# A change to a kernel

A Trainium2 kernel in Tile for eight cores. Each change is traced through the code before it is run; then its result is given, and at the end why.

## The inputs

From the reference program:

~~~python
kernel_name = 'mk_early_fusion_d1_tok_img768_r4_4321bd'
~~~

The reference program's inputs, by name, type and shape, before any split over the cores:

~~~text
x: bfloat16 [4, 3, 64, 64]
txt: bfloat16 [4, 128, 192]
L0_tok_conv_w: bfloat16 [192, 3, 4, 4]
L0_tok_conv_b: bfloat16 [192]
L0_tok_k_w: bfloat16 [96, 192]
L0_tok_k_b: bfloat16 [96]
L0_tok_v_w: bfloat16 [96, 192]
L0_tok_v_b: bfloat16 [96]
L0_tok_q_w: bfloat16 [96, 192]
L0_tok_q_b: bfloat16 [96]
L0_tok_proj_w: bfloat16 [192, 96]
L0_tok_proj_b: bfloat16 [192]
L0_attn_Wqkv: bfloat16 [192, 576]
L0_attn_bqkv: bfloat16 [576]
L0_attn_Wb1: bfloat16 [192, 128]
L0_attn_Wb2: bfloat16 [128, 60]
L0_attn_temperature: bfloat16 [1]
L0_attn_Wproj: bfloat16 [192, 192]
L0_attn_bproj: bfloat16 [192]
L0_attn_ln_w: bfloat16 [192]
L0_attn_ln_b: bfloat16 [192]
L0_attn_mn_w: bfloat16 [16]
L0_attn_mn_b: bfloat16 [16]
L0_ffn_router_w: bfloat16 [8, 192]
L0_ffn_w1: bfloat16 [8, 512, 192]
L0_ffn_w2: bfloat16 [8, 192, 512]
~~~

## The kernel

This version passes the check below.

~~~python
from contextlib import ExitStack
import numpy as np
from concourse import bass, mybir
F32 = mybir.dt.float32
BF = mybir.dt.bfloat16
ALU = mybir.AluOpType
ACT = mybir.ActivationFunctionType
AX = mybir.AxisListType
GROUP = [list(range(8))]
EPS = 1e-5
def input_shard_spec():
    ab = ("core_a", "core_b")
    al = ("core_a", "core_b", "hbm")
    return {
        "x": (ab, None, None, None),
        "txt": (ab, None, None),
        "L0_ffn_w1": (al, None, None),
        "L0_ffn_w2": (al, None, None),
    }
def _tables():
    d = np.arange(192)
    blk = np.zeros((192, 12, 17), np.float32)
    blk[d, d // 16, :] = 1.0
    blk = blk.reshape(2, 96, 204).transpose(1, 0, 2).reshape(96, 408)
    m = np.arange(96)[:, None]
    n = np.arange(96)[None, :]
    neg = np.where(m <= n, 0.0, -1e30).astype(np.float32)
    p = np.arange(96)
    ev = ((p // 16) % 2 == 0).astype(np.float32)
    cst = np.zeros((96, 506), np.float32)
    cst[:, 0:408] = blk
    cst[:, 408:504] = neg
    cst[:, 504] = ev
    cst[:, 505] = 1.0 - ev
    return cst
def kernel(tc, ins, outs):
    nc = tc.nc
    import ml_dtypes
    out = outs[0]
    I = {k[3:] if k.startswith("L0_") else k: v[tuple([slice(None)] * len(v.shape))] for k, v in ins.items()}
    cst_np = _tables()
    cst_d = nc.inline_tensor(cst_np.astype(ml_dtypes.bfloat16), name="cst_tab")
    sel_np = np.stack([np.zeros((96, 408), np.float32), cst_np[:, 0:408]])
    sel_d = nc.inline_tensor(sel_np.astype(ml_dtypes.bfloat16), name="sel_tab")
    pid = nc.partition_id()
    r = pid % 2
    nosync = mybir.DependencyInfo(mybir.DependencyClass.NoSync, mybir.DependencyReason.DATA)
    group = {"load": None, "done": []}
    def table(name):
        p = nc.scalar.preload_act_table_set(name)
        for d in group["done"]:
            tc.add_manual_dep(p.ins, d.ins.name, nosync, reason="act table")
        group["load"], group["done"] = p, []
    def act(*a, **k):
        i = nc.scalar.activation(*a, **k)
        tc.add_manual_dep(i.ins, group["load"].ins.name, nosync, reason="act table")
        group["done"].append(i)
        return i
    with (
        ExitStack() as stack,
        tc.sbuf_pool(name="w", bufs=1) as wp,
        tc.sbuf_pool(name="a", bufs=1) as ap,
        tc.psum_pool(name="ps", bufs=6) as pp,
        tc.psum_pool(name="pw", bufs=2) as pq2,
    ):
        def ps(name, pool=pp):
            t = pool.tile([128, 512], F32, name=name, tag="ps" if pool is pp else "pw")
            return t
        def psb(name, pool=pp):
            t = pool.tile([128, 1024], BF, name=name, tag="ps" if pool is pp else "pw")
            return t
        mm = nc.tensor.matmul
        V = nc.vector
        A = nc.scalar
        qw = wp.tile([96, 2, 192], BF, name="qw")
        pw = wp.tile([96, 2, 96], BF, name="pw")
        cw = wp.tile([96, 2, 3, 4, 4], BF, name="cw")
        vw = wp.tile([96, 192], BF, name="vw")
        xp = wp.tile([12, 16, 16, 4], BF, name="xp")
        brow = wp.tile([1, 384], BF, name="brow")
        cb = wp.tile([96, 2], BF, name="cb")
        vb = wp.tile([96, 1], BF, name="vb")
        tx = wp.tile([96, 2, 192], BF, name="tx")
        wq = wp.tile([96, 2, 576], BF, name="wq")
        w1n = wp.tile([128, 4, 192], BF, name="w1n")
        w2n = wp.tile([96, 2, 512], BF, name="w2n")
        lw = wp.tile([96, 2], BF, name="lw")
        lb = wp.tile([96, 2, 97], BF, name="lb")
        bq = wp.tile([1, 576], BF, name="bq")
        wb1 = wp.tile([96, 2, 128], BF, name="wb1")
        wb2 = wp.tile([128, 12, 5], BF, name="wb2")
        cst = wp.tile([96, 506], BF, name="cst")
        mr = wp.tile([96, 408], BF, name="mr")
        tmp = wp.tile([96, 1], BF, name="tmp")
        wj = wp.tile([96, 2, 192], BF, name="wj")
        mw = wp.tile([96, 1], BF, name="mw")
        mb = wp.tile([96, 97], BF, name="mb")
        bj = wp.tile([1, 192], BF, name="bj")
        rw = wp.tile([8, 192], BF, name="rw")
        x = I["x"]
        def pc(src):
            return src.rearrange("(c p) -> p c", p=96)
        def pcd(src):
            return src.rearrange("(c p) d -> p c d", p=96)
        def xload(eng, c):
            eng.dma_start(
                out=xp[c * 4 : c * 4 + 4].rearrange("p g w s -> p g (w s)"),
                in_=x[0, c].rearrange("(g i) w -> i g w", i=4),
            )
        def rep6(src):
            return src.unsqueeze(0).unsqueeze(2).broadcast_to([6, 16, 1])
        K16 = float(np.sqrt(16.0 * EPS))
        ONE2 = 1.0019378662109375
        def ones(t):
            V.memset(t.bitcast(F32), ONE2)
        stack.enter_context(
            tc.manual_schedule(
                engines={mybir.EngineType.PE, mybir.EngineType.Activation, mybir.EngineType.DVE, mybir.EngineType.SP}
            )
        )
        table("natural_log_exp_and_others")
        ident = wp.tile([128, 128], BF, name="ident")
        nc.gpsimd.memset(ident[:], 0.0)
        nc.gpsimd.affine_select(
            out=ident[:],
            in_=ident[:],
            compare_op=ALU.not_equal,
            fill=1.0,
            base=0,
            pattern=[[-1, 128]],
            channel_multiplier=1,
        )
        cwp = wp.tile([96, 2, 4, 32], BF, name="cwp")
        P = wp.tile([128, 256], BF, name="P")
        oh = wp.tile([1, 128], BF, name="oh")
        oh96 = wp.tile([1, 97], BF, name="oh96")
        cbp = wp.tile([96, 2, 128], BF, name="cbp")
        vbp = wp.tile([96, 128], BF, name="vbp")
        kc = wp.tile([128, 4], F32, name="kc")
        Wp = wp.tile([97, 2, 576], BF, name="Wp")
        wvr = wp.tile([97, 2, 192], F32, name="wvr")
        wt = wp.tile([128, 1792], BF, name="wt")
        wall = wp.tile([128, 8, 1792], BF, name="wall")
        onef = wp.tile([1, 96], F32, name="onef")
        sm = ap.tile([96, 3], F32, name="sm")
        mvx = ap.tile([96, 2, 2], F32, name="mvx")
        mv = ap.tile([96, 3, 2], F32, name="mv")
        xnT = ap.tile([97, 2, 384], BF, name="xnT")
        gv = ap.tile([96, 4, 12, 17], BF, name="gv")
        oT = ap.tile([97, 2, 192], BF, name="oT")
        dm = wp.tile([128, 256], BF, name="dm")
        V.memset(dm[:], 0.0)
        V.memset(cwp[:], 0.0)
        ones(P[:])
        V.memset(oh[:], 0.0)
        V.memset(oh[:, 12:13], 1.0)
        V.memset(oh96[:], 0.0)
        V.memset(oh96[:, 96:97], 1.0)
        V.memset(lb[:], 0.0)
        ones(xnT[96:97, :, :].rearrange("p c n -> p (c n)"))
        ones(oT[96:97, :, :].rearrange("p c n -> p (c n)"))
        V.memset(mb[:], 0.0)
        V.memset(vbp[:], 0.0)
        V.memset(cbp[:], 0.0)
        V.memset(kc[:, 0:1], EPS)
        V.memset(kc[:, 1:2], EPS * EPS)
        V.memset(kc[:, 2:3], -1.0)
        V.memset(kc[:, 3:4], K16 * 1e-6)
        V.memset(onef[:], 1.0)
        V.memset(sm[:], 1.0)
        V.memset(mvx[:], 1.0)
        V.memset(mv[:], 1.0)
        V.memset(gv[:, :, :, 16], 1.0)
        V.memset(wvr[96:97, 1, :], 0.0)
        V.memset(wt[96:128, 0:1024], 0.0)
        def warm(n):
            if n:
                d = ps("dummy", pq2)
                for _ in range(n):
                    mm(d[:, 0:256], dm[:, 0:128], dm[:], start=True, stop=True)
        S, Q, G = nc.sync, nc.scalar, nc.gpsimd
        S.dma_start(out=qw[:, 0, :], in_=I["tok_q_w"][:, :])
        Q.dma_start(out=qw[:, 1, :], in_=I["tok_k_w"][:, :])
        S.dma_start(out=cw[:], in_=I["tok_conv_w"].rearrange("(c p) a i j -> p c a i j", p=96))
        xload(Q, 0)
        S.dma_start(out=brow[:, 0:96], in_=I["tok_q_b"].unsqueeze(0))
        Q.dma_start(out=brow[:, 96:192], in_=I["tok_k_b"].unsqueeze(0))
        xload(S, 1)
        xload(Q, 2)
        G.dma_start(out=cb[:], in_=pc(I["tok_conv_b"]))
        G.dma_start(out=pw[:], in_=pcd(I["tok_proj_w"]))
        G.dma_start(out=vw[:], in_=I["tok_v_w"][:, :])
        S.dma_start(out=brow[:, 192:384], in_=I["tok_proj_b"].unsqueeze(0))
        S.dma_start(out=vb[:], in_=pc(I["tok_v_b"]))
        S.dma_start(out=tx[:, 1, :], in_=I["txt"][0, 32:128, :])
        S.dma_start(out=tx[64:96, 0, :], in_=I["txt"][0, 0:32, :])
        S.dma_start(out=wq[:], in_=pcd(I["attn_Wqkv"]))
        S.dma_start(out=lb[:, :, 96], in_=pc(I["attn_ln_b"]))
        S.dma_start(out=lw[:], in_=pc(I["attn_ln_w"]))
        S.dma_start(out=w1n[:], in_=I["ffn_w1"][0].rearrange("(p t) h -> p t h", t=4))
        S.dma_start(out=w2n[:], in_=I["ffn_w2"][0].rearrange("(c p) i -> p c i", p=96))
        S.dma_start(out=bq[:], in_=I["attn_bqkv"].unsqueeze(0))
        S.dma_start(out=wb1[:], in_=pcd(I["attn_Wb1"]))
        S.dma_start(out=wb2[:], in_=I["attn_Wb2"].rearrange("p (h k) -> p h k", k=5))
        S.dma_start(out=tmp[:], in_=I["attn_temperature"].unsqueeze(0).broadcast_to([96, 1]))
        S.dma_start(out=cst[:], in_=cst_d[:, :])
        G.dma_start(out=mr[:], in_=sel_d[bass.ds(r, 1), :, :].rearrange("o p f -> (o p) f"))
        S.dma_start(out=wj[:], in_=pcd(I["attn_Wproj"]))
        S.dma_start(out=mw[:], in_=rep6(I["attn_mn_w"]))
        S.dma_start(out=mb[:, 96:97], in_=rep6(I["attn_mn_b"]))
        S.dma_start(out=bj[:], in_=I["attn_bproj"].unsqueeze(0))
        S.dma_start(out=rw[:], in_=I["ffn_router_w"][:, :])
        pt = psb("pt")
        ptv = pt[0:96, 0:384].rearrange("p (a d) -> p a d", d=96)
        warm(8)
        for k in range(2):
            for c in range(2):
                nc.tensor.transpose(ptv[:, 2 * c + k, :], qw[:, k, c * 96 : c * 96 + 96], ident[0:96, 0:96])
        wT = wp.tile([96, 4, 96], BF, name="wT")
        V.tensor_copy(wT[:], ptv)
        V.tensor_copy(cwp[:, :, :, 0:12].rearrange("p c j a -> p c a j"), cw[:].rearrange("p c a i j -> p c (a i) j"))
        cwv = [cwp[:, c].rearrange("p j a -> p (j a)") for c in range(2)]
        V.tensor_copy(cbp[:, :, 12:13], cb[:].unsqueeze(2))
        pq = ps("pq")
        warm(2)
        for c in range(2):
            mm(pq[:, 0:192], cwv[c], wT[:, 2 * c : 2 * c + 2, :], start=c == 0, stop=False)
        warm(2)
        for c in range(2):
            mm(pq[:, 0:192], cbp[:, c], wT[:, 2 * c : 2 * c + 2, :], start=False, stop=False)
        mm(pq[:, 0:192], oh[:], brow[:, 0:192], start=False, stop=True)
        pt2 = psb("pt2", pq2)
        for c in range(2):
            nc.tensor.transpose(pt2[0:96, c * 96 : c * 96 + 96], pw[:, c, :], ident[0:96, 0:96])
        def split(name, psum, eng):
            w = wp.tile([128, 2, 192], BF, name=name)
            eng(w[:, 0, :], psum)
            V.tensor_tensor(out=w[:, 1, :], in0=psum, in1=w[:, 0, :], op=ALU.subtract)
            return w
        for j, eng in enumerate((V.tensor_copy, A.copy, V.tensor_copy, A.copy)):
            eng(P[32 * j : 32 * j + 12, :].rearrange("p (g w) -> p g w", g=16), xp[:, :, :, j])
        wqk = split("wqk", pq[:, 0:192], A.copy)
        V.tensor_copy(cwp[:, :, 0, 12:13], cb[:].unsqueeze(2))
        V.tensor_copy(vbp[:, 12:13], vb[:])
        wTp = wp.tile([96, 192], BF, name="wTp")
        A.copy(wTp[:], pt2[0:96, 0:192])
        pqk = [ps("pqq"), ps("pqk")]
        for k in range(2):
            for s in range(2):
                mm(pqk[k][0:96, 0:256], wqk[:, s, k * 96 : k * 96 + 96], P[:], start=s == 0, stop=s == 1)
        pv = ps("pv", pq2)
        for c in range(2):
            mm(pv[0:96, c * 192 : c * 192 + 192], vw[:, c * 96 : c * 96 + 96], wTp[:], start=True, stop=True)
        qT = ap.tile([96, 2, 256], BF, name="qT")
        kT = ap.tile([96, 2, 256], BF, name="kT")
        sc = float(1.0 / np.sqrt(96.0))
        A.activation(qT[:, 0], pqk[0][0:96, 0:256], ACT.Copy, scale=sc)
        V.scalar_tensor_tensor(
            out=qT[:, 1], in0=pqk[0][0:96, 0:256], scalar=sc, in1=qT[:, 0], op0=ALU.mult, op1=ALU.subtract
        )
        A.copy(kT[:, 0], pqk[1][0:96, 0:256])
        V.tensor_tensor(out=kT[:, 1], in0=pqk[1][0:96, 0:256], in1=kT[:, 0], op=ALU.subtract)
        NT = [(0, 96), (96, 96), (192, 64)]
        ss_ = [ps(f"s{i}") for i in range(3)]
        nmx = ap.tile([96, 3], F32, name="nmx")
        Pm = ap.tile([96, 3, 256], BF, name="Pm")
        vpt = wp.tile([96, 2, 192], BF, name="vpt")
        for i, (n0, nn) in enumerate(NT):
            for k, (a, b) in enumerate(((0, 0), (1, 0), (0, 1))):
                mm(ss_[i][0:nn, 0:256], qT[:, a, n0 : n0 + nn], kT[:, b], start=k == 0, stop=k == 2)
            if i == 0:
                A.copy(vpt[:], pv[0:96, 0:384].rearrange("p (c d) -> p c d", c=2))
            V.tensor_reduce(nmx[0:nn, i : i + 1], ss_[i][0:nn, 0:256], axis=AX.X, op=ALU.max, negate=True)
            act(Pm[0:nn, i, :], ss_[i][0:nn, 0:256], ACT.Exp, bias=nmx[0:nn, i : i + 1], accum_out=sm[0:nn, i : i + 1])
        pvp = ps("pvp", pq2)
        for c in range(2):
            mm(pvp[:, 0:192], cwv[c], vpt[:, c, :], start=c == 0, stop=False)
        mm(pvp[:, 0:192], vbp[:], wTp[:], start=False, stop=False)
        mm(pvp[:, 0:192], oh[:], brow[:, 192:384], start=False, stop=True)
        x1 = ap.tile([96, 4, 192], BF, name="x1")
        xn = ap.tile([96, 4, 192], BF, name="xn")
        lwf = wp.tile([96, 2, 2], F32, name="lwf")
        wvp = split("wvp", pvp[:, 0:192], V.tensor_copy)
        def rstd2(name, var, n):
            lg = ap.tile([96, 2, n], F32, name=name + "l")
            act(lg[:, 0, :], var, ACT.Ln, bias=kc[0:96, 0:1])
            act(lg[:, 1, :], var, ACT.Ln, bias=kc[0:96, 1:2], scale=1.0 + EPS)
            rd = ap.tile([96, 2, n], F32, name=name + "r")
            act(rd[:], lg[:], ACT.Exp, scale=-0.5)
            return rd
        def xtext(kind, dst, eng=V):
            for p0, p1, a, i in TX:
                eng.tensor_scalar(
                    dst[p0:p1, i, :],
                    tx[p0:p1, a, :],
                    mvx[p0:p1, a, 0:1],
                    rdx[p0:p1, kind, a : a + 1],
                    op0=ALU.subtract,
                    op1=ALU.mult,
                )
        pas = [psb(f"pa{i}") for i in range(3)]
        def paT(i):
            n0, nn = NT[i]
            for m in range(2):
                nc.tensor.transpose(
                    pas[i][:, m * 96 : m * 96 + nn], Pm[0:nn, i, m * 128 : m * 128 + 128], ident[0:nn, 0:nn]
                )
        aT = ap.tile([128, 2, 256], BF, name="aT")
        def paC(i, eng):
            n0, nn = NT[i]
            eng(aT[:, :, n0 : n0 + nn], pas[i][:, 0:192].rearrange("p (m n) -> p m n", m=2)[:, :, 0:nn])
        pvv = ps("pvv")
        pbq = [ps("pbq", pq2), None]
        def bqrow(hh):
            lo, w = ((384, 192), (0, 384))[hh]
            for c in range(2):
                mm(pbq[hh][0:97, 0:w], lb[:, c, :], wq[:, c, lo : lo + w], start=c == 0, stop=False)
            mm(pbq[hh][0:97, 0:w], oh96[:], bq[:, lo : lo + w], start=False, stop=True)
        paT(0)
        paC(0, V.tensor_copy)
        bqrow(0)
        stx = ap.tile([96, 2, 6], F32, name="stx")
        TX = [(0, 96, 1, 3), (64, 96, 0, 2)]
        for p0, p1, a, i in TX:
            V.bn_stats(out=stx[p0:p1, a, :], in_=tx[p0:p1, a, :])
            V.bn_aggr(out=mvx[p0:p1, a, :], in_=stx[p0:p1, a, :])
        for s in range(2):
            for m in range(2):
                mm(
                    pvv[:, m * 192 : m * 192 + 192],
                    P[:, m * 128 : m * 128 + 128],
                    wvp[:, s, :],
                    start=s == 0 and m == 0,
                    stop=s == 1,
                    skip_group_check=True,
                )
        paT(1)
        paC(1, V.tensor_copy)
        paT(2)
        Vv = ap.tile([128, 2, 192], BF, name="Vv")
        A.copy(Vv[:], pvv[:, 0:384].rearrange("p (m d) -> p m d", m=2))
        paC(2, V.tensor_copy)
        rs = ap.tile([96, 3], F32, name="rs")
        rs2 = ap.tile([96, 3], F32, name="rs2")
        V.reciprocal(rs[:], sm[:])
        V.tensor_tensor(out=rs2[:], in0=rs[:], in1=rs[:], op=ALU.mult)
        rdx = rstd2("tx", mvx[:, :, 1], 2)
        A.activation(wvr[96:97, 0, :], pbq[0][96:97, 0:192], ACT.Copy, scale=0.5)
        h = ap.tile([96, 4, 192], F32, name="h")
        nc.gpsimd.memset(Wp[96:97, 1, 0:384], 1.0)
        nc.gpsimd.tensor_copy(lwf[:, 0, :], lw[:])
        nc.gpsimd.tensor_scalar(lwf[:, 1, :], lw[:], 0.5, None, op0=ALU.mult)
        for c in range(2):
            nc.gpsimd.tensor_scalar(wvr[0:96, c, :], wq[:, c, 384:576], lwf[:, 1, c : c + 1], None, op0=ALU.mult)
        for c in range(2):
            nc.gpsimd.tensor_scalar(Wp[0:96, c, 0:384], wq[:, c, 0:384], lwf[:, 0, c : c + 1], None, op0=ALU.mult)
        w2p = wp.tile([128, 4, 12], BF, name="w2p")
        for k, (s_, f_) in enumerate(((0, 0.25), (2, 0.25), (1, 0.5), (3, 0.5))):
            nc.gpsimd.tensor_scalar(w2p[:, k, :], wb2[:, :, s_], f_, None, op0=ALU.mult)
        tcl = wp.tile([96, 1], F32, name="tcl")
        nc.gpsimd.tensor_scalar(tcl[:], tmp[:], 0.1, 2.0, op0=ALU.max, op1=ALU.min)
        nc.gpsimd.tensor_scalar(tcl[:], tcl[:], 0.5, None, op0=ALU.mult)
        mskf = wp.tile([96, 2], F32, name="mskf")
        nc.gpsimd.tensor_copy(mskf[:], cst[:, 504:506])
        nc.gpsimd.tensor_copy(h[64:96, 2, :], tx[64:96, 0, :])
        nc.gpsimd.tensor_copy(h[:, 3, :], tx[:, 1, :])
        neg = wp.tile([96, 4, 96], BF, name="neg")
        msk = wp.tile([96, 4, 96], BF, name="msk")
        nc.gpsimd.tensor_copy(neg[:], cst[0:96, 408:504].unsqueeze(1).broadcast_to([96, 4, 96]))
        nc.gpsimd.tensor_scalar(msk[:], neg[:], -1.0, None, op0=ALU.is_ge)
        st = ap.tile([96, 3, 6], F32, name="st")
        us_ = [ps(f"u{i}") for i in range(3)]
        for i, (n0, nn) in enumerate(NT):
            for m in range(2):
                mm(us_[i][0:nn, 0:192], aT[:, m, n0 : n0 + nn], Vv[:, m, :], start=m == 0, stop=m == 1)
            V.bn_stats(out=st[0:nn, i, :], in_=us_[i][0:nn, 0:192])
            V.bn_aggr(out=mv[0:nn, i, :], in_=st[0:nn, i, :])
        def hcopy(i):
            n0, nn = NT[i]
            A.activation(h[0:nn, i, :], us_[i][0:nn, 0:192], ACT.Copy, scale=rs[0:nn, i : i + 1])
        pw1 = psb("pw1", pq2)
        for c in range(2):
            for t in range(4):
                nc.tensor.transpose(
                    pw1[0:96, c * 512 + t * 128 : c * 512 + t * 128 + 128], w1n[:, t, c * 96 : c * 96 + 96], ident[:]
                )
        pw2 = psb("pw2", pq2)
        w2v = w2n[:].rearrange("p c (i t) -> p c t i", t=4)
        for t in range(4):
            for c in range(2):
                nc.tensor.transpose(pw2[:, t * 192 + c * 96 : t * 192 + c * 96 + 96], w2v[:, c, t, :], ident[0:96, 0:96])
        pbq[1] = ps("pbq1")
        bqrow(1)
        hcopy(0)
        hcopy(1)
        vr = ap.tile([96, 3], F32, name="vr")
        V.tensor_tensor(out=vr[:], in0=mv[:, :, 1], in1=rs2[:], op=ALU.mult)
        rd = rstd2("im", vr[:], 3)
        table("exp_and_others")
        V.tensor_copy(wt[0:96, 0:1024], pw1[0:96, 0:1024])
        A.copy(wt[:, 1024:1792], pw2[:, 0:768])
        with tc.collective(replica_groups=GROUP, shared_outs=[wall[:]], sems=1) as cc:
            inc = cc.remote_dma_broadcast_einops(wall[:], wt[:], remote_sem=cc.sems[0], repeat="R p f -> S p R f")
            cc.wait_inc(cc.sems[0], inc, acquire=[wall[:]])
        sA = ap.tile([96, 2, 3], F32, name="sA")
        V.tensor_tensor(out=sA[:], in0=rd[:], in1=rs[:].unsqueeze(1).broadcast_to([96, 2, 3]), op=ALU.mult)
        nb = ap.tile([96, 3], F32, name="nb")
        xtext(0, x1)
        V.scalar_tensor_tensor(out=nb[:], in0=mv[:, :, 0], scalar=-1.0, in1=sA[:, 1, :], op0=ALU.mult, op1=ALU.mult)
        for i, (n0, nn) in enumerate(NT):
            V.tensor_scalar(
                x1[0:nn, i, :], us_[i][0:nn, 0:192], mv[0:nn, i, 0:1], sA[0:nn, 0, i : i + 1], op0=ALU.subtract, op1=ALU.mult
            )
        wm = wp.tile([97, 2, 12], F32, name="wm")
        wv = wvr[:].rearrange("p c (h e) -> p c h e", e=16)
        x1T = ap.tile([96, 2, 384], BF, name="x1T")
        px = [psb("px"), psb("px")]
        def pxT(k, src, i):
            for c in range(2):
                nc.tensor.transpose(
                    px[k][0:96, c * 384 + i * 96 : c * 384 + i * 96 + 96],
                    src[:, i, c * 96 : c * 96 + 96],
                    ident[0:96, 0:96],
                )
        warm(2)
        for i in (3, 0, 1, 2):
            pxT(0, x1, i)
        warm(2)
        V.tensor_copy(x1T[:].rearrange("p c n -> p (c n)"), px[0][0:96, 0:768])
        for i in range(2):
            A.activation(xn[:, i, :], us_[i][0:96, 0:192], ACT.Identity, scale=sA[:, 1, i : i + 1], bias=nb[:, i : i + 1])
        A.copy(Wp[96:97, 0, 0:384], pbq[1][96:97, 0:384])
        hcopy(2)
        pss = ps("pss")
        for c in range(2):
            mm(pss[:, 0:384], wb1[:, c, :], x1T[:, c, :], start=c == 0, stop=c == 1)
        n0, nn = NT[2]
        V.tensor_scalar(
            xn[0:nn, 2, :], us_[2][0:nn, 0:192], mv[0:nn, 2, 0:1], sA[0:nn, 1, 2:3], op0=ALU.subtract, op1=ALU.mult
        )
        xtext(1, xn, nc.gpsimd)
        V.tensor_reduce(wm[:], wv, axis=AX.X, op=ALU.add)
        nc.gpsimd.tensor_scalar(wm[:], wm[:], -1.0 / 16.0, None, op0=ALU.mult)
        for c in range(2):
            nc.gpsimd.tensor_tensor(
                out=Wp[:, c, 384:576].rearrange("p (h e) -> p h e", e=16),
                in0=wm[:, c].unsqueeze(2).broadcast_to([97, 12, 16]),
                in1=wv[:, c],
                op=ALU.add,
            )
        for i in (0, 1, 2, 3):
            pxT(1, xn, i)
        th = ap.tile([128, 384], BF, name="th")
        act(th[:], pss[:, 0:384], ACT.Tanh, scale=0.5)
        us = ap.tile([128, 384], BF, name="us")
        warm(3)
        V.tensor_copy(xnT[0:96].rearrange("p c n -> p (c n)"), px[1][0:96, 0:768])
        V.scalar_tensor_tensor(out=us[:], in0=th[:], scalar=1.0, in1=pss[:, 0:384], op0=ALU.add, op1=ALU.mult)
        own = xnT[:, :, bass.ds(r * 192, 192)]
        qf = ap.tile([96, 2, 192], BF, name="qf")
        kf = ap.tile([96, 2, 192], BF, name="kf")
        qp = ap.tile([96, 2, 2, 192], BF, name="qp")
        kn = ap.tile([96, 3, 192], BF, name="kn")
        vs = ap.tile([96, 4, 192], F32, name="vs")
        T = ap.tile([96, 4, 4, 12], F32, name="T")
        du = ap.tile([96, 4, 12], F32, name="du")
        def elu1(out_, src, shape, name):
            e = ap.tile(shape, BF, name=name)
            act(e[:], src, ACT.Exp, bias=kc[0:96, 2:3])
            V.scalar_tensor_tensor(out=out_, in0=e[:], scalar=1.0, in1=src, op0=ALU.min, op1=ALU.max)
        def qk(f, base):
            pk = ps("pk")
            for co in range(2):
                for ci in range(2):
                    mm(
                        pk[0:96, co * 192 : co * 192 + 192],
                        Wp[:, ci, base + co * 96 : base + co * 96 + 96],
                        own[:, ci, :],
                        start=ci == 0,
                        stop=ci == 1,
                    )
            return pk[0:96, 0:384].rearrange("p (c n) -> p c n", c=2)
        pkq = qk(qf, 0)
        ppm = ps("ppm")
        for i in range(4):
            mm(ppm[0:96, i * 48 : i * 48 + 48], us[:, i * 96 : i * 96 + 96], w2p[:], start=True, stop=True)
        elu1(qf[:], pkq, [96, 2, 192], "eq")
        act(T[:], ppm[0:96, 0:192].rearrange("p (i k h) -> p i k h", i=4, k=4), ACT.Tanh)
        pkk = qk(kf, 192)
        for s in range(2):
            nc.gpsimd.tensor_scalar(qp[:, :, s, :], qf[:], mskf[:, s : s + 1], None, op0=ALU.mult)
        V.tensor_tensor(out=du[:], in0=T[:, :, 2, :], in1=T[:, :, 3, :], op=ALU.subtract)
        elu1(kf[:], pkk, [96, 2, 192], "ek")
        for i in range(4):
            pkv = ps("pkv", pq2)
            lo = 192 if i < 3 else 384
            for c in range(2):
                mm(
                    pkv[0:96, lo - 192 : 384],
                    xnT[:, c, i * 96 : i * 96 + 96],
                    Wp[:, c, lo:576],
                    start=c == 0,
                    stop=c == 1,
                )
            if i < 3:
                elu1(kn[:, i, :], pkv[0:96, 0:192], [96, 192], f"en{i}")
            V.tensor_copy(vs[:, i, :], pkv[0:96, 192:384])
        am = ap.tile([96, 4, 12], F32, name="am")
        a0 = ap.tile([96, 4, 12], F32, name="a0")
        V.tensor_scalar(a0[:], T[:, :, 0, :], 1.0, None, op0=ALU.add)
        V.scalar_tensor_tensor(out=am[:], in0=T[:, :, 1, :], scalar=1.0, in1=a0[:], op0=ALU.add, op1=ALU.mult)
        table("silu_and_others")
        AT = ap.tile([96, 2, 3, 4, 96], BF, name="AT")
        def score(t, g, eng):
            pc_ = ps("pc")
            if eng == "A":
                mm(pc_[0:96, 0:384], ident[0:96, 0:96], neg[:], start=True, stop=False, skip_group_check=True)
            for c in range(2):
                mm(
                    pc_[0:96, c * 192 : c * 192 + 192],
                    kf[32 * g : 32 * g + 32, c, t * 96 : t * 96 + 96],
                    qp[32 * g : 32 * g + 32, c, :, t * 96 : t * 96 + 96],
                    start=eng != "A",
                    stop=eng != "A" or c == 1,
                    skip_group_check=True,
                )
            src = pc_[0:96, 0:384].rearrange("p (a n) -> p a n", a=4)
            if eng == "A":
                A.activation(AT[:, t, g], src, ACT.Relu)
            else:
                V.tensor_tensor(out=AT[:, t, g], in0=src, in1=msk[:], op=ALU.mult)
        yy = ap.tile([96, 4, 12], F32, name="yy")
        act(yy[:], du[:], ACT.Sin, scale=1.5707963)
        y2 = ap.tile([96, 4, 12], F32, name="y2")
        V.tensor_tensor(out=y2[:], in0=yy[:], in1=yy[:], op=ALU.mult)
        zz = ap.tile([96, 4, 12], F32, name="zz")
        V.scalar_tensor_tensor(out=zz[:], in0=y2[:], scalar=-0.5, in1=am[:], op0=ALU.add, op1=ALU.mult)
        score(0, 0, "A")
        score(0, 1, "V")
        t1 = ap.tile([96, 4, 12], F32, name="t1")
        act(t1[:], zz[:], ACT.Tanh, scale=-0.5)
        t2 = ap.tile([96, 4, 12], F32, name="t2")
        act(t2[:], t1[:], ACT.Tanh, scale=tcl[:, 0:1])
        score(0, 2, "A")
        for i in range(4):
            V.scalar_tensor_tensor(
                out=gv[:, i, :, 0:16],
                in0=t2[:, i, :].unsqueeze(2).broadcast_to([96, 12, 16]),
                scalar=3.0,
                in1=vs[:, i, :].rearrange("p (h e) -> p h e", e=16),
                op0=ALU.add,
                op1=ALU.mult,
            )
        score(1, 0, "A")
        score(1, 1, "V")
        score(1, 2, "A")
        table("natural_log_exp_and_others")
        pbj = ps("pbj", pq2)
        for c in range(2):
            mm(pbj[0:97, 0:192], mb[:], wj[:, c, :], start=c == 0, stop=False)
        mm(pbj[0:97, 0:192], oh96[:], bj[:], start=False, stop=True)
        wjp = wp.tile([97, 2, 192], BF, name="wjp")
        rT = wp.tile([96, 2, 8], BF, name="rT")
        prw = psb("prw", pq2)
        for c in range(2):
            nc.tensor.transpose(prw[0:96, c * 8 : c * 8 + 8], rw[:, c * 96 : c * 96 + 96], ident[0:8, 0:8])
        A.copy(wjp[96:97, 0, :], pbj[96:97, 0:192])
        A.copy(rT[:], prw[0:96, 0:16].rearrange("p (c e) -> p c e", c=2))
        gvf = gv[:].rearrange("p i h e -> p i (h e)")
        gvo = ap.tile([96, 2, 204], BF, name="gvo")
        V.tensor_copy(gvo[:], gvf[:, bass.ds(r * 2, 2), :])
        b0 = ap.tile([96, 2, 204], BF, name="b0")
        b1 = ap.tile([96, 2, 204], BF, name="b1")
        po = [ps("po0"), ps("po1")]
        for t in range(2):
            mm(po[t][0:96, 0:204], lb[:, 0, 0:96], cst[:, 0:204], start=True, stop=False, skip_group_check=True)
        pst = ps("pst")
        for c in range(2):
            for i in range(2):
                mm(pst[0:96, c * 204 : c * 204 + 204], kn[:, i, c * 96 : c * 96 + 96], gvf[:, i, :], start=i == 0, stop=i == 1)
        V.tensor_tensor(out=b0[:].rearrange("p c f -> p (c f)"), in0=pst[0:96, 0:408], in1=mr[:], op=ALU.mult)
        pst1 = ps("pst1")
        for c in range(2):
            mm(
                pst1[0:96, c * 204 : c * 204 + 204],
                kn[:, bass.ds(r * 2, 1), c * 96 : c * 96 + 96].rearrange("p o d -> p (o d)"),
                gvo[:, 0, :],
                start=True,
                stop=True,
            )
        V.tensor_tensor(out=b1[:].rearrange("p c f -> p (c f)"), in0=pst1[0:96, 0:408], in1=cst[0:96, 0:408], op=ALU.mult)
        for t in range(2):
            for g in range(3):
                for q_ in range(4):
                    hd = (q_ // 2) * 6 + 2 * g + q_ % 2
                    mm(
                        po[t][0:96, hd * 17 : hd * 17 + 17],
                        AT[:, t, g, q_, :],
                        gvo[:, t, hd * 17 : hd * 17 + 17],
                        start=False,
                        stop=False,
                        skip_group_check=True,
                    )
            bs = [b0] if t == 0 else [b0, b1]
            for b in bs:
                for c in range(2):
                    mm(
                        po[t][0:96, 0:204],
                        qf[:, c, t * 96 : t * 96 + 96],
                        b[:, c, :],
                        start=False,
                        stop=b is bs[-1] and c == 1,
                        skip_group_check=True,
                    )
        mwf = wp.tile([96, 1], F32, name="mwf")
        nc.gpsimd.tensor_copy(mwf[:], mw[:])
        nc.gpsimd.tensor_scalar(wjp[0:96], wj[:], mwf[:, 0:1], None, op0=ALU.mult)
        ho = ap.tile([96, 2, 192], F32, name="ho")
        nc.gpsimd.tensor_copy(ho[:], h[:, bass.ds(r * 2, 2), :])
        h2 = ap.tile([96, 2, 192], F32, name="h2")
        y = ap.tile([96, 2, 192], BF, name="y")
        yT = ap.tile([96, 2, 192], BF, name="yT")
        o = ap.tile([96, 2, 192], BF, name="o")
        pov = [po[t][0:96, 0:204].rearrange("p (h e) -> p h e", e=17) for t in range(2)]
        sq = ap.tile([96, 2, 12, 16], F32, name="sq")
        d2 = ap.tile([96, 2, 12], F32, name="d2")
        sn = ap.tile([96, 2, 12], F32, name="sn")
        rr = ap.tile([96, 2, 12], F32, name="rr")
        for t in range(2):
            A.activation(sq[:, t], pov[t][:, :, 0:16], ACT.Square)
            A.activation(d2[:, t], pov[t][:, :, 16], ACT.Square, scale=K16, bias=kc[0:96, 3:4])
            V.tensor_reduce(sn[:, t], sq[:, t], axis=AX.X, op=ALU.add)
            V.tensor_tensor(out=sn[:, t], in0=sn[:, t], in1=d2[:, t], op=ALU.add)
        warm(6)
        for t in range(2):
            act(rr[:, t], sn[:, t], ACT.Ln, scale=1.0 / 16.0)
            act(rr[:, t], rr[:, t], ACT.Exp, scale=-0.5)
            V.tensor_tensor(
                out=o[:, t, :].rearrange("p (h e) -> p h e", e=16),
                in0=pov[t][:, :, 0:16],
                in1=rr[:, t].unsqueeze(2).broadcast_to([96, 12, 16]),
                op=ALU.mult,
            )
        pot = [psb("pot0"), psb("pot1")]
        ph = [ps("ph0"), ps("ph1")]
        for t in range(2):
            for c in range(2):
                nc.tensor.transpose(pot[t][0:96, c * 96 : c * 96 + 96], o[:, t, c * 96 : c * 96 + 96], ident[0:96, 0:96])
            warm(2 - t)
            A.copy(oT[0:96, :, t * 96 : t * 96 + 96], pot[t][0:96, 0:192].rearrange("p (c n) -> p c n", c=2))
        mv2 = ap.tile([96, 2, 2], F32, name="mv2")
        st2 = ap.tile([96, 2, 6], F32, name="st2")
        r2 = ap.tile([96, 2], F32, name="r2")
        for t in range(2):
            for c in range(2):
                k = 97 if c == 0 else 96
                mm(ph[t][0:96, 0:192], oT[0:k, c, t * 96 : t * 96 + 96], wjp[0:k, c, :], start=c == 0, stop=c == 1)
            warm(1 - t)
            V.tensor_tensor(out=h2[:, t, :], in0=ph[t][0:96, 0:192], in1=ho[:, t, :], op=ALU.add)
            V.bn_stats(out=st2[:, t, :], in_=h2[:, t, :])
            V.bn_aggr(out=mv2[:, t, :], in_=st2[:, t, :])
            act(r2[:, t : t + 1], mv2[:, t, 1:2], ACT.Ln, bias=kc[0:96, 0:1])
            act(r2[:, t : t + 1], r2[:, t : t + 1], ACT.Exp, scale=-0.5)
        table("silu_and_others")
        warm(8)
        pyt = [psb("pyt0"), psb("pyt1")]
        for t in range(2):
            V.tensor_scalar(y[:, t, :], h2[:, t, :], mv2[:, t, 0:1], r2[:, t : t + 1], op0=ALU.subtract, op1=ALU.mult)
            for c in range(2):
                nc.tensor.transpose(pyt[t][0:96, c * 96 : c * 96 + 96], y[:, t, c * 96 : c * 96 + 96], ident[0:96, 0:96])
        for t in range(2):
            V.tensor_copy(yT[:, :, t * 96 : t * 96 + 96], pyt[t][0:96, 0:192].rearrange("p (c n) -> p c n", c=2))
        warm(3)
        pr = ps("pr", pq2)
        for t in range(2):
            for c in range(2):
                mm(pr[0:96, t * 8 : t * 8 + 8], yT[:, c, t * 96 : t * 96 + 96], rT[:, c, :], start=c == 0, stop=c == 1)
        hTs = {}
        def up(e):
            hT = ap.tile([128, 4, 192], BF, name="hT", bufs=5)
            for k in range(2):
                pe = ps("pe")
                for j in range(2):
                    it = 2 * k + j
                    for c in range(2):
                        mm(
                            pe[:, j * 192 : j * 192 + 192],
                            wall[0:96, e, c * 512 + it * 128 : c * 512 + it * 128 + 128],
                            yT[:, c, :],
                            start=c == 0,
                            stop=c == 1,
                        )
                act(hT[:, 2 * k : 2 * k + 2, :], pe[:, 0:384].rearrange("p (j n) -> p j n", j=2), ACT.Silu)
            hTs[e] = hT
        m8 = ap.tile([96, 2, 8], F32, name="m8")
        zt = ap.tile([96, 2, 8], F32, name="zt")
        dz = ap.tile([96, 2, 8], F32, name="dz")
        ee = ap.tile([96, 2, 8], F32, name="ee")
        se = ap.tile([96, 2], F32, name="se")
        es = ap.tile([96, 2, 8], F32, name="es")
        prv = pr[0:96, 0:16].rearrange("p (t e) -> p t e", t=2)
        for t in range(2):
            V.max(out=m8[:, t, :], in_=pr[0:96, t * 8 : t * 8 + 8])
        V.tensor_tensor(out=zt[:], in0=prv, in1=m8[:, :, 0:1].broadcast_to([96, 2, 8]), op=ALU.subtract)
        act(zt[:], zt[:], ACT.Tanh, scale=0.5)
        V.tensor_scalar(dz[:], zt[:], -1.0, 1.0, op0=ALU.mult, op1=ALU.add)
        V.reciprocal(dz[:], dz[:])
        V.scalar_tensor_tensor(out=ee[:], in0=zt[:], scalar=1.0, in1=dz[:], op0=ALU.add, op1=ALU.mult)
        V.tensor_reduce(se[:], ee[:], axis=AX.X, op=ALU.add)
        rz = ap.tile([96, 2], F32, name="rz")
        V.reciprocal(rz[:], se[:])
        for t in range(2):
            V.scalar_tensor_tensor(
                out=es[:, t, :],
                in0=pr[0:96, t * 8 : t * 8 + 8],
                scalar=m8[:, t, 1:2],
                in1=ee[:, t, :],
                op0=ALU.is_ge,
                op1=ALU.mult,
            )
        up(0)
        up(1)
        pim = ps("pim", pq2)
        for t in range(2):
            mm(pim[0:1, 0:8], rz[:, t : t + 1], ee[:, t, :], start=t == 0, stop=t == 1)
        im = ap.tile([1, 8], F32, name="im")
        V.tensor_copy(im[:], pim[0:1, 0:8])
        iall = ap.tile([1, 8, 8], F32, name="iall")
        with tc.collective(replica_groups=GROUP, shared_outs=[iall[:]], sems=1) as cc:
            inc = cc.remote_dma_broadcast_einops(iall[:], im[:], remote_sem=cc.sems[0], repeat="R p f -> S p R f")
            cc.wait_inc(cc.sems[0], inc, acquire=[iall[:]])
        up(2)
        up(3)
        pib = ps("pib", pq2)
        mm(pib[0:96, 0:64], onef[:], iall[:].rearrange("p r e -> p (r e)"), start=True, stop=True)
        bal = ap.tile([96, 8], F32, name="bal")
        V.tensor_reduce(bal[:], pib[0:96, 0:64].rearrange("p (r e) -> p e r", r=8), axis=AX.X, op=ALU.add)
        V.tensor_scalar(bal[:], bal[:], 0.1, 0.91, op0=ALU.mult, op1=ALU.add)
        rb = ap.tile([96, 8], F32, name="rb")
        V.reciprocal(rb[:], bal[:])
        gw = ap.tile([96, 2, 8], F32, name="gw")
        dn = ap.tile([96, 2], F32, name="dn")
        V.tensor_tensor(out=gw[:], in0=es[:], in1=rb[:].unsqueeze(1).broadcast_to([96, 2, 8]), op=ALU.mult)
        V.tensor_reduce(dn[:], gw[:], axis=AX.X, op=ALU.add)
        rdn = ap.tile([96, 2], F32, name="rdn")
        V.reciprocal(rdn[:], dn[:])
        for t in range(2):
            V.tensor_scalar(gw[:, t, :], gw[:, t, :], rdn[:, t : t + 1], None, op0=ALU.mult)
        mine = ap.tile([96, 2, 192], BF, name="mine")
        acc = h2
        for e in range(8):
            if e > 0 and e + 3 < 8:
                up(e + 3)
            hT = hTs[e]
            pf = ps("pf", pq2)
            nxt = mine if e == 7 else ap.tile([96, 2, 192], F32, name="acc", bufs=3)
            for t in range(2):
                for it in range(4):
                    mm(
                        pf[0:96, t * 192 : t * 192 + 192],
                        hT[:, it, t * 96 : t * 96 + 96],
                        wall[:, e, 1024 + it * 192 : 1024 + it * 192 + 192],
                        start=it == 0,
                        stop=it == 3,
                    )
            for t in range(2):
                V.scalar_tensor_tensor(
                    out=nxt[:, t, :],
                    in0=pf[0:96, t * 192 : t * 192 + 192],
                    scalar=gw[:, t, e : e + 1],
                    in1=acc[:, t, :],
                    op0=ALU.mult,
                    op1=ALU.add,
                )
            acc = nxt
        oall = ap.tile([96, 8, 384], BF, name="oall")
        with tc.collective(replica_groups=GROUP, shared_outs=[oall[:]], sems=1) as cc:
            inc = cc.remote_dma_broadcast_einops(
                oall[:], mine[:].rearrange("p t d -> p (t d)"), remote_sem=cc.sems[0], repeat="R p f -> S p R f"
            )
            cc.wait_inc(cc.sems[0], inc, acquire=[oall[:]])
        ov = out.rearrange("b (r t p) d -> p (b r) t d", r=2, t=2, p=96)
        for k in range(4):
            eng = nc.sync if k % 2 == 0 else nc.scalar
            eng.dma_start(
                out=ov[:, 2 * k : 2 * k + 2],
                in_=oall[:, 2 * k : 2 * k + 2, :].rearrange("p r (t d) -> p r t d", t=2),
            )
~~~

## The check

Each version is built for the chip and then run in the instruction-level simulator with its race detector on. The run must end, and the outputs must be finite and agree with the reference within bounds. A version can fail by a data race, a semaphore race, a deadlock, NaN or inf, wrong values, a read of memory that it has not written, or a refusal by the build. The simulator fills memory that was never written with NaN and refuses most reads of bytes that still belong to an earlier tile. Tile gives a tile its slot at its first write; tiles of one tag take their slots in the order in which the code first writes them, while other ready work may be reordered; a deadlock over slots is found when the kernel is built. The race detector takes semaphore waits and drains, with what follows from them, as order. Queue order serves between TensorE's matmuls and transposes, except in the row-tile case below; on another engine it does not order a compute instruction's write after an earlier compute instruction's read, whatever the distance. It also counts as data races, when nothing orders them, two engines on one PSUM bank and 32-partition quadrant, reads included; two matmuls from different row tiles of one tiling mode into one bank and quadrant; and two Pool instructions in which different Q7 cores both read or both write the same 16 partitions, the cores being counted from each operand's start partition. A wait on an engine's compute instruction covers its earlier compute instructions. Most reads of SBUF or PSUM bytes last written under another tensor's name are refused, padding included.

## Change 1, to the kernel above

~~~diff
--- before.py
+++ after.py
@@ -1,6 +1,13 @@
 from contextlib import ExitStack
 import numpy as np
 from concourse import bass, mybir
+from concourse.kernels.custom_comms.operand import DstId, remote_transfer
+from concourse.libnrt import (
+    TRN2_NUM_CORES_PER_NODE,
+    PhysicalAddress,
+    get_dma_mask_from_physical,
+    logical_to_physical_core_id,
+)
 F32 = mybir.dt.float32
 BF = mybir.dt.bfloat16
 ALU = mybir.AluOpType
@@ -17,6 +24,17 @@
         "L0_ffn_w1": (al, None, None),
         "L0_ffn_w2": (al, None, None),
     }
+SEND_ENGINES = 8
+ARMS = 4
+def _to_first(arm):
+    node = arm.logical - arm.logical % TRN2_NUM_CORES_PER_NODE
+    rel = arm.logical - node
+    dst = logical_to_physical_core_id(rel - rel % 8, arm.node_id_4 & 1, trn_type="TRN2")
+    free = get_dma_mask_from_physical(arm.pa.phys, dst)
+    mine = [e for e in range(16) if free >> e & 1][-SEND_ENGINES:]
+    assert len(mine) == SEND_ENGINES
+    pa = PhysicalAddress.from_phys(dst)
+    return rel % 8, DstId(rid=pa.rid, pnc=pa.pnc), sum(1 << e for e in mine)
 def _tables():
     d = np.arange(192)
     blk = np.zeros((192, 12, 17), np.float32)
@@ -677,7 +695,7 @@
                 mm(pr[0:96, t * 8 : t * 8 + 8], yT[:, c, t * 96 : t * 96 + 96], rT[:, c, :], start=c == 0, stop=c == 1)
         hTs = {}
         def up(e):
-            hT = ap.tile([128, 4, 192], BF, name="hT", bufs=5)
+            hT = ap.tile([128, 4, 192], BF, name="hT", bufs=8)
             for k in range(2):
                 pe = ps("pe")
                 for j in range(2):
@@ -747,42 +765,44 @@
         for t in range(2):
             V.tensor_scalar(gw[:, t, :], gw[:, t, :], rdn[:, t : t + 1], None, op0=ALU.mult)
         mine = ap.tile([96, 2, 192], BF, name="mine")
-        acc = h2
-        for e in range(8):
-            if e > 0 and e + 3 < 8:
-                up(e + 3)
+        acc = [h2[:, 0, :], h2[:, 1, :]]
+        got = [nc.dram_tensor(f"got{t}", [8, 96, 192], BF) for t in range(2)]
+        def down(e, t):
             hT = hTs[e]
             pf = ps("pf", pq2)
-            nxt = mine if e == 7 else ap.tile([96, 2, 192], F32, name="acc", bufs=3)
+            for it in range(4):
+                mm(
+                    pf[0:96, 0:192],
+                    hT[:, it, t * 96 : t * 96 + 96],
+                    wall[:, e, 1024 + it * 192 : 1024 + it * 192 + 192],
+                    start=it == 0,
+                    stop=it == 3,
+                )
+            nxt = mine[:, t, :] if e == 7 else ap.tile([96, 192], F32, name="acc", bufs=3)[:]
+            V.scalar_tensor_tensor(
+                out=nxt, in0=pf[0:96, 0:192], scalar=gw[:, t, e : e + 1], in1=acc[t], op0=ALU.mult, op1=ALU.add
+            )
+            acc[t] = nxt
+        ov = out.rearrange("b (r t p) d -> (b r) t p d", r=2, t=2, p=96)
+        with tc.collective(replica_groups=GROUP, shared_outs=[g[:, :, :] for g in got], sems=2) as cc:
             for t in range(2):
-                for it in range(4):
-                    mm(
-                        pf[0:96, t * 192 : t * 192 + 192],
-                        hT[:, it, t * 96 : t * 96 + 96],
-                        wall[:, e, 1024 + it * 192 : 1024 + it * 192 + 192],
-                        start=it == 0,
-                        stop=it == 3,
+                for e in range(8):
+                    if t == 0 and 0 < e < 5:
+                        up(e + 3)
+                    down(e, t)
+                for arm in tc.SwitchCoreId([mybir.EngineType.Pool], n=TRN2_NUM_CORES_PER_NODE * ARMS):
+                    rank, to, engines = _to_first(arm)
+                    cc.remote_dma_fused(
+                        [
+                            remote_transfer(
+                                dst_ids=[to],
+                                dma_engine_mask=engines,
+                                remote_sem=cc.sems[t].sem,
+                                src=mine[:, t, :],
+                                dst=got[t][rank],
+                            )
+                        ]
                     )
-            for t in range(2):
-                V.scalar_tensor_tensor(
-                    out=nxt[:, t, :],
-                    in0=pf[0:96, t * 192 : t * 192 + 192],
-                    scalar=gw[:, t, e : e + 1],
-                    in1=acc[:, t, :],
-                    op0=ALU.mult,
-                    op1=ALU.add,
-                )
-            acc = nxt
-        oall = ap.tile([96, 8, 384], BF, name="oall")
-        with tc.collective(replica_groups=GROUP, shared_outs=[oall[:]], sems=1) as cc:
-            inc = cc.remote_dma_broadcast_einops(
-                oall[:], mine[:].rearrange("p t d -> p (t d)"), remote_sem=cc.sems[0], repeat="R p f -> S p R f"
-            )
-            cc.wait_inc(cc.sems[0], inc, acquire=[oall[:]])
-        ov = out.rearrange("b (r t p) d -> p (b r) t d", r=2, t=2, p=96)
-        for k in range(4):
-            eng = nc.sync if k % 2 == 0 else nc.scalar
-            eng.dma_start(
-                out=ov[:, 2 * k : 2 * k + 2],
-                in_=oall[:, 2 * k : 2 * k + 2, :].rearrange("p r (t d) -> p r t d", t=2),
-            )
+                    if rank == 0:
+                        cc.wait_inc(cc.sems[t], 8 * SEND_ENGINES, acquire=[got[t][:, :, :]])
+                S.dma_start(out=ov[:, t], in_=got[t][:, :, :])
~~~

### Trace

1. Hunks in order.
   - Imports: `remote_transfer`, `DstId` and the core-id helpers come in.
   - New constants `SEND_ENGINES = 8` and `ARMS = 4`, and `_to_first(arm)`, which returns a rank, a destination id and an engine mask.
   - `hT` goes from `bufs=5` to `bufs=8`.
   - The expert loop is split into `down(e, t)` per token half: `pf` (tag `pw`) uses columns 0:192 only, and `acc` becomes a `[96, 192]` tile, `bufs=3`.
   - `oall` and its broadcast go. Two DRAM tensors `got0` and `got1`, `[8, 96, 192]` BF, replace them, with a collective of two semaphores, a Pool switch over core ids, and one SP output DMA per half.

2. The `hT` ring. `up(0)` to `up(3)` are written before the loop. In t = 0, `0 < e < 5` gives `up(4)` at e = 1, `up(5)` at e = 2, `up(6)` at e = 3 and `up(7)` at e = 4. `down(4, 0)` runs after `up(7)`, and `up(4)` came three trips before it. Does t = 1 still find expert 0? It reads `hTs[0]` to `hTs[7]` again, so all eight must stay live, and the ring has eight slots. No ninth `hT` is requested, so no slot wait can close a cycle.

3. Space. One `hT` slot is 4·192·2 = 1536 bytes per partition, and three more add 4608. `oall` frees 8·384·2 = 6144. Each `acc` slot falls from 1536 to 768 bytes, which frees 2304 more. SBUF use therefore falls. `got` lives in DRAM.

4. The `pw` ring of two banks. Sixteen `pf` tiles are written, one per `down`. The first is (0,0), the second (1,0), and (2,0) takes the slot of (0,0) after `V.scalar_tensor_tensor` of (0,0) has read it. That VectorE instruction needs `gw`, which needs `pib`, which needs `iall`. Can PE block something that `iall` needs? `im` and `pim` are written before `up(2)`, and `pib` precedes the loop on PE. The `up(4)` and `up(5)` matmuls need `wall`, `yT`, `pe` slots and ScalarE, none of which depends on `gw`. No cycle appears. At the middle trip (7,0) the result goes to `mine[:, 0, :]`, and at (0,1) `acc[1]` is still `h2[:, 1, :]`.

5. The matmul group. Each `pf` has four matmuls, `start` at it = 0 and `stop` at it = 3, all with 128 contraction rows, into one bank. With one group per bank, no second start clears the bits of an open group. The Trainium skill's PSUM page makes the start clear a whole bank on the written quadrants, which here holds nothing else live. Before the change two groups shared the bank one after the other, so this is simpler.

6. The `acc` chain. Trip (0,0) reads `h2[:, 0, :]` and writes slot 0; (1,0) reads slot 0 and writes slot 1; (3,0) returns to slot 0 after (1,0) has read it. In t = 1 the ring continues. All accesses are on VectorE, and Tile tracks them and issues their waits. The values are the old sum with the same scalars: `gw[:, t, e : e + 1]` per half.

7. Indices of the output. Old view `p (b r) t d`, new view `(b r) t p d`; the merged step of `b` and `r` is 192 rows. `ov[:, t]` is `[8, 96, 192]`, matching `got[t]`. The rank is `rel % 8`, where the old broadcast placed senders by `R`. `GROUP` lists 0 to 7, so rank = 2b + r agrees with `r = pid % 2`. Types are BF on both sides, and the old SP DMA already wrote `out` from BF without a cast, so no new cast falls on SP.

8. Semaphores. Each core sends `mine[:, t, :]` once, through a mask of eight engines, with `remote_sem=cc.sems[t].sem`. If each masked engine posts one increment, as the Trainium skill's DMA page describes for participating engines, core 0 sees 8·8 = 64 per half. The wait is `8 * SEND_ENGINES` = 64. Can increments of half 1 fill the wait of half 0? They go to `cc.sems[1]`, so no. All 64 are needed, so no partial set meets the wait. Whether the fused instruction posts exactly one per masked engine sits in an unseen line.

9. Send of half 0 against writes of half 1. Pool reads `mine[:, 0, :]` while VectorE later writes `mine[:, 1, :]` at (7,1). The byte ranges are disjoint, 384 bytes each per partition. The send's read of half 0 waits on VectorE's (7,0) write through Tile. `got0` and `got1` are separate tensors, so the SP read of `got0` does not meet arrivals in `got1`.

10. Core 0's read. The wait sits in the Pool arm under `if rank == 0`, with `acquire=[got[t][:, :, :]]`. The SP DMA reads the same `got[t]`, so Tile sees the acquire as its writer and orders SP after the Pool switch. SP holds nothing that senders need while it waits, since sending is Pool's work. Pool on core 0 sends its own part before it waits, because `cc.remote_dma_fused` precedes `cc.wait_inc`. Other cores send half 0 without waiting for the count on `got[0]`, so that wait closes no ring.

11. Cores 1 to 7. `S.dma_start(out=ov[:, t], in_=got[t][:, :, :])` stands outside the switch, so every core runs it. `DstId` always names `rel - rel % 8`, the first core. Who writes `got` on core 3? No printed line does. Core 3 then copies never-written DRAM to its own `out`. That is harmless only if the result is taken from the first core and a plain DMA of unwritten DRAM is not refused. The printed kernel has `input_shard_spec` and no line on outputs, so neither point is decided here. `out` of core 3 is its own tensor, so it cannot overwrite core 0's. This is the weakest place.

12. The arms. The loop covers `TRN2_NUM_CORES_PER_NODE * ARMS` ids, and each arm takes its mask from `get_dma_mask_from_physical` and asserts eight engines. Every printed quantity is resolved when the kernel is built. The source is SBUF with 96 partitions, divisible by eight, and the destination is contiguous DRAM. Operands are legal as far as printed lines show. The crossbar transpose hazard with remote writes does not arise, since all transposes here are on TensorE.

13. Weighing. Rings, banks, sums, indices and semaphore counts all close. The riskiest new access is the SP read of `got[t]`: on core 0 it is closed by `cc.wait_inc(cc.sems[t], 8 * SEND_ENGINES, acquire=[got[t][:, :, :]])`, while on the other cores it copies unwritten DRAM into an output that the design evidently regards as unused. If the check judged every core's output, the first failure would be NaN there, or a refused read. The forecast is a pass, with that reservation.

Verdict before the run: it passes the check (chance of passing: 66 in 100).

### Result

The version produced NaN or inf.

~~~text
concourse.bass_interp.WorkerFailure: Worker process crashed during simulation: 2 (exit code 1), 3 (exit code 1), 5 (exit code 1), 7 (exit code 1)
Worker 2 raised bass_rust.NonfiniteError: got0 has 147456 nan elements, 100%
(The other workers' errors are in this exception's `raised`, and on stderr.)
~~~

## Trying a fix

Step 11 found it: workers 2, 3, 5 and 7 are not `rank == 0`, so nobody sends to their `got0`. All 8·96·192 = 147456 elements are NaN when the unguarded `S.dma_start` reads them; `got1` shares the slip. The copy belongs in the receiving arm, on Pool.

~~~diff
--- before.py
+++ after.py
@@ -806,3 +806,3 @@
                     if rank == 0:
                         cc.wait_inc(cc.sems[t], 8 * SEND_ENGINES, acquire=[got[t][:, :, :]])
-                S.dma_start(out=ov[:, t], in_=got[t][:, :, :])
+                        G.dma_start(out=ov[:, t], in_=got[t][:, :, :])
~~~

Only the core that receives both halves reads `got0` and `got1`, and its copy waits for that arm's count of 64. Pool on that core is held between halves, but no peer's half-0 send needs it afterwards, so no cycle forms. No space is added. The open risk is that `out` on the seven other cores stays unwritten, which fails if the check reads it. Chance of passing: 66 in 100.

The patched version passed the check.

The run confirms that no core besides the receiver needs to read `got`, and that an unwritten `out` on the other seven cores is accepted; it was not run on a chip. The patch cures the fault for both halves. It gives up the copy on SP: core 0's Pool now waits for half 0 before sending half 1. Issuing both copies after both sends would avoid that, a variant that no run tested.

## Why change 1 failed

The rule comes from the check and the message: a plain DMA's read of never-written bf16 DRAM fails on any core where it runs, even if only the first core's result counts. `wait_inc` under `if rank == 0` did not hold back the other cores' copy. Before the change `oall` was written on every core by its broadcast, so each output DMA read delivered data.

On a chip the other cores would copy leftover DRAM bytes into their own `out`, and only the checker objects.

The trace in hindsight. Step 11 reached the fault: "Core 3 then copies never-written DRAM to its own `out`". It made this harmless only if the result is taken from the first core and an unwritten DRAM read is not refused, and wrongly held that neither point is decided; step 13 then forecast a pass. The stated check settles the second point: memory never written holds NaN, and a version fails by reading memory that it has not written. The first point was open, and the patched version bears it out: it passes with `out` unwritten on the other cores. Step 13 also tied the failure to the judging of every core's output, while the read alone was enough.

Step 10 is also false in saying that Pool on core 0 sends "before it waits": in the failing version `cc.wait_inc` holds no engine, and later accesses of `got[t]`, there the SP copy, wait for the count. Its conclusion that no ring of waits forms stands. In the patched version the copy is on Pool, so Pool does wait there, and still no ring forms. Step 8's count of 64 is unchanged.

To carry over. When a broadcast to all cores becomes a send to one core, list every later read of the landing buffer that still runs on the other cores, and ask who writes those bytes there.
